# A change to a kernel

A Trainium2 kernel in raw Bass. Each change is traced through the code before it is run; then its result is given, and at the end why.

## The inputs

The reference program's inputs, by name, type and shape:

~~~text
L0_attn_x: float32 [2, 2048, 256]
L0_attn_ln1_w: float32 [256]
L0_attn_ln1_b: float32 [256]
L0_attn_q_w: float32 [64, 256]
L0_attn_q_b: float32 [64]
L0_attn_k_w: float32 [64, 256]
L0_attn_k_b: float32 [64]
L0_attn_v_w: float32 [256, 256]
L0_attn_v_b: float32 [256]
L0_attn_o_w: float32 [256, 256]
L0_attn_o_b: float32 [256]
L0_attn_ln2_w: float32 [256]
L0_attn_ln2_b: float32 [256]
L0_attn_f1_w: float32 [1024, 256]
L0_attn_f1_b: float32 [1024]
L0_attn_f2_w: float32 [256, 1024]
L0_attn_f2_b: float32 [256]
L0_ffn_gate_w: float32 [8, 256]
L0_ffn_w1: float32 [8, 1024, 256]
L0_ffn_b1: float32 [8, 1024]
L0_ffn_w2: float32 [8, 256, 1024]
L0_ffn_b2: float32 [8, 256]
L0_c: float32 [2, 256]
L0_wmod: float32 [256, 1536]
~~~

## The kernel

This version passes the check below. Parts that the changes do not touch are left out, as marked.

~~~python
from contextlib import ExitStack
import numpy as np
import concourse.bass as bass
from concourse import mybir
F32 = mybir.dt.float32
F32R = mybir.dt.float32r
BF16 = mybir.dt.bfloat16
I32 = mybir.dt.int32
U32 = mybir.dt.uint32
ALU = mybir.AluOpType
ACT = mybir.ActivationFunctionType
AX_X = mybir.AxisListType.X
P = 128
LN_EPS = 1e-5
ATTN_EPS = 1e-6
DVE_ROUND = 67
POOL_ROUND = 9
def adaln_moe_program(nc, x, c, wmod, wqk, qk_b, ln1_w, ln1_b, v_w, v_b, o_w, o_b, ln2_w, ln2_b,
                      f1, f1_b, f2, f2_b, gate, w1, b1, w2, b2, out):
    B, N, D = x.shape
    KD = D // P
    H = f1.shape[-1]
    MH = H // P
    E = w1.shape[0]
    T = B * N
    TT = 2
    NT = B * TT
    GB = TT * P
    GW = NT * P
    NG = N // GB
    NF = wqk.shape[-1] // 2
# ... lines 32 to 39 stand in the diff
        def sb(name, shape, dt=F32):
            return ctx.enter_context(nc.sbuf_tensor(name, shape, dt))
        at = {}
        def sb_marked(name, shape, dt=F32):
            t = sb(name, shape, dt)
            at[name] = nc.sbuf_base - int(np.prod(shape[1:])) * 4
            return t
        def sb_over(name, shape, under, off=0):
            return nc.alloc_sbuf_tensor_at(name, shape, F32, offset=at[under] + off)
# ... lines 49 to 54 left out
        up_hi = [sb(f"up_hi{s}", [P, KD, H], F32R) for s in (0, 1)]
        up_lo = [sb_marked(f"up_lo{s}", [P, KD, H], F32R) for s in (0, 1)]
# ... lines 57 to 68 left out
        gb_bc = sb("gb_bc", [P, 2, D])
# ... lines 70 to 74 left out
        b1_cur = sb("b1_cur", [P, MH])
        b2_cur = sb("b2_cur", [P, D])
        ones = sb("ones", [P, P])
        ident = sb("ident", [P, P])
# ... lines 79 to 82 left out
        slot_base = sb("slot_base", [P, E])
        neg_half = sb("neg_half", [P, NT])
        xa = sb("xa", [P, NT, D])
        hob = sb("hob", [P, NT, D])
        xn1 = sb("xn1", [P, NT, D])
        xt1_hi, xt1_lo = (sb(f"xt1_{s}", [P, KD, GW], F32R) for s in ("hi", "lo"))
        xt2_hi = sb_marked("xt2_hi", [P, KD, GW], F32R)
# ... lines 90 to 96 stand in the diff
        val = sb("val", [P, NT, DV])
        state = sb("state", [P, B, DV])
        h2 = sb("h2", [P, NT, D])
        xn2 = sb("xn2", [P, NT, D])
# ... lines 101 to 103 left out
        act_hi = sb_marked("act_hi", [P, MH, GW], F32R)
        act_lo = sb_marked("act_lo", [P, MH, GW], F32R)
        RING = 4
# ... lines 107 to 123 left out
        place = sb("place", [P, NT, E])
        place2 = sb("place2", [P, 2, NT, E])
        pos = sb("pos", [P, 2 * NT])
# ... lines 127 to 151 stand in the diff
        v_raw = x2[:, 0:2, :]
        o_raw = x2[:, 2:4, :]
        wqk_raw = res[:, 0, :].rearrange("p (k n) -> p k n", k=KD)
        wvo_raw = hob[:, 0:2, :]
        rep = sb_over("rep", [P, 8, P], "xt2_hi")
        cvec = sb("cvec", [P, KD, B])
        csig = sb("csig", [P, KD, B])
        TP = [bank("tp0"), bank("tp1")]
        AT = [bank("at0"), bank("at1"), bank("at2")]
        FF = [bank("ff0"), bank("ff1")]
        YP = bank("yp")
        mod_bank = [TP[0], TP[1], FF[0], FF[1], FF[0], FF[1]]
# ... lines 164 to 171 stand in the diff
                s[name] = sem(name)
            return s[name]
        for name in """ld_c ld_mod ld_mod_rest ld_vec ld_attn ld_ffn ld_first ld_rows consts mod_w mod_c silu_e silu_rep mod_mm mod_copied mod_ready
                prep_vec wvo_mm wvo_raw_ready wprep ffn_bias ffn_bias_mm bias_ready first_hi first_set pool_step dve_step
# ... lines 176 to 189 left out
        def alone(eng):
            eng.sem_inc(s["passed"], 1)
        def group_of(src, b, g):
            return src.rearrange("b (g t p) d -> b g p t d", t=TT, p=P)[b, g]
        def bc(ap, shape):
            return ap.broadcast_to(shape)
# ... lines 196 to 204 stand in the diff
            wmod_in = wmod.rearrange("(k p) n -> p k n", p=P)
            sp.dma_start(cvec[:], c).then_inc(s["ld_c"], 16)
# ... lines 207 to 248 left out
            store_x2(NG - 2)
            load_residual(NG - 1)
            store_x2(NG - 1)
            sp.wait_ge(s["h3_ready"], NG)
            sp.wait_ge(s["res_ready"], NG)
# ... lines 254 to 280 stand in the diff
            def product(dst, lhs, rhs, chunks):
                last = None
                for k in range(chunks):
                    lh, ll = lhs(k)
                    rh, rl = rhs(k)
                    pe.matmul(dst, lh, rh, start=(k == 0), stop=False)
# ... lines 287 to 293 stand in the diff
            def mod_products(n, b):
                for k in range(KD):
                    last = pe.matmul(mod_bank[2 * n + b][:], rep[:, B * k + b, :], wmod_raw[:, k, 512 * n:512 * n + 512],
                                     start=(k == 0), stop=(k == KD - 1))
                last.then_inc(s["mod_mm"], 1)
# ... lines 299 to 301 left out
            for k in range(KD):
                for n in range(KD):
                    last = pe.matmul(FF[1][:, D * k:D * k + D], v_raw[:, n, P * k:P * k + P], o_raw[:, n, :],
                                     start=(n == 0), stop=(n == KD - 1))
            last.then_inc(s["wvo_mm"], 1)
            pe.wait_ge(s["ld_vec"], 16 * 5)
            for k in range(KD):
                last = pe.matmul(YP[:, D:D + 1], wqk_raw[:, k, :], vec[:, LN1B.start + k:LN1B.start + k + 1],
# ... lines 310 to 314 left out
            for k in range(KD):
                last = pe.matmul(YP[:, 0:D], rep[:, 6 + k, :], o_raw[:, k, :], start=False, stop=(k == KD - 1))
            last.then_inc(s["wvo_mm"], 1)
# ... lines 318 to 321 left out
            def ffn_bias():
                pe.wait_ge(s["ld_ffn"], 16 * 6)
                for m in range(MH):
                    for k in range(KD):
                        last = pe.matmul(YP[:, F1B.start + m:F1B.start + m + 1], raw_up[:, k, P * m:P * m + P],
                                         vec[:, LN2B.start + k:LN2B.start + k + 1], start=(k == 0), stop=(k == KD - 1))
                last.then_inc(s["ffn_bias_mm"], 1)
            def transpose_group(src, banks, done):
                for k in range(KD):
                    for t in range(NT):
                        last = pe.transpose(banks[k][:, P * t:P * t + P], src[:, t, P * k:P * k + P], ident[:])
                    last.then_inc(s[done], 1)
# ... lines 334 to 345 left out
            def t3(g, A):
# ... lines 347 to 349 left out
                else:
                    pe.wait_ge(s["h2_ready"], NG)
                    pe.wait_ge(s["state_ready"], NG * B)
                transpose_group(h3, TP, "t3_done")
            def queries_keys(a):
                pe.wait_ge(s["t1_hi"], a * KD + KD)
                pe.wait_ge(s["t1_lo"], a * KD + KD)
                product(AT[0][:], lambda k: (wqk_hi[:, k, :], wqk_lo[:, k, :]),
                        lambda k: (xt1_hi[:, k, :], xt1_lo[:, k, :]), KD).then_inc(s["qk_done"], 1)
            def route(g):
                pe.wait_ge(s["t3_copied"], g * KD + KD)
                pe.wait_ge(s["x2_ready"], g * B + B)
                for t in range(NT):
                    for k in range(KD):
                        last = pe.matmul(YP[:, E * t:E * t + E], h3t[:, k, P * t:P * t + P], gate_sb[:, k, :],
                                         start=(k == 0), stop=(k == KD - 1))
                last.then_inc(s["gate_done"], 1)
            def values(a):
                for j in range(2):
                    for t in (2 * j, 2 * j + 1):
                        tok = slice(P * t, P * t + P)
                        last = product(AT[1 + j][:, D * (t % 2):D * (t % 2) + D],
# ... lines 372 to 374 left out
            def ffn_up(f, chunks, first=False):
                for m in chunks:
# ... lines 377 to 381 left out
                    hid = slice(P * m, P * m + P)
# ... lines 383 to 426 left out
            def carry(a, b):
                for t in range(TT):
                    last = pe.matmul(carry_bank[b][:, 0:DV], kt[:, TT * b + t, :], val[:, TT * b + t, :],
                                     start=(t == 0), stop=(t == TT - 1))
                last.then_inc(s["kv_done"], 1)
# ... lines 432 to 499 left out
            with pe.Fori(2, NG - 1) as i:
                iteration(i, True, True, True, True)
            iteration(NG - 1, True, True, True, False)
# ... lines 503 to 550 stand in the diff
            def step(ins):
# ... lines 552 to 558 stand in the diff
            def normed(kind, n, src, dst):
                act.wait_ge(s[SHIFTED[kind]], n + 1)
                for t in range(NT):
                    last = act.activation(dst[:, t, 0:D], src[:, t, 0:D], ACT.Identity, bias=shift[kind][:, t:t + 1],
                                          scale=rstd[kind][:, t:t + 1])
                    if t == TT - 1:
                        last.then_inc(s[NORMED[kind]], 1)
                last.then_inc(s[NORMED[kind]], 1)
# ... lines 567 to 584 left out
            def mod_copies(n):
                for b in range(B):
                    act.wait_ge(s["mod_mm"], 2 * n + b + 1)
                    act.activation(mod[:, b, 2 * n:2 * n + 2, :].rearrange("p j d -> p (j d)"), mod_bank[2 * n + b][:],
                                   ACT.Copy).then_inc(s["mod_copied"], 1)
# ... lines 590 to 593 left out
            def head(hi, banks, done, sem_out, base):
                for k in range(KD):
                    act.wait_ge(s[done], base + k + 1)
                    act.activation(hi[:, k, :], banks[k][:], ACT.Copy).then_inc(s[sem_out], 1)
            def gelu(f, chunks):
                for m in chunks:
                    act.wait_ge(s["ff1_done"], f * MH + m + 1)
                    act.wait_ge(s["act_split"], f * MH + max(0, m - RING + 1))
# ... lines 602 to 604 left out
            def iteration(i, A, F, G, NEXT, first=False):
# ... lines 606 to 610 left out
                if A:
                    act.wait_ge(s["elu_min"], i + 1)
                    act.activation(elu[:], elu[:], ACT.Exp).then_inc(s["elu_exp"], 1)
# ... lines 614 to 646 left out
                if A:
                    act.wait_ge(s["ff1_done"], i * MH)
# ... lines 649 to 656 left out
            iteration(NG - 1, True, True, True, False)
            iteration(NG, False, True, True, False)
            act.wait_ge(s["ld_first"], 32)
            act.activation(up_hi[0][:], first_up[:], ACT.Copy).then_inc(s["first_hi"], 1)
            act.activation(down_hi[0][:], first_down[:], ACT.Copy).then_inc(s["first_hi"], 1)
# ... lines 662 to 709 stand in the diff
            step(V.memset(kz[:], 0.0))
            step(V.memset(val[:, :, D:DV], 1.0))
            step(V.memset(neg_half[:], -0.5))
            step(V.memset(ones_bf[:], 1.0))
            step(V.memset(h3[:, :, META:ROW], 0.0))
# ... lines 715 to 729 left out
            for n, src in enumerate((LN1B, VB)):
                for k in range(KD):
                    V.tensor_scalar(rep[:, 4 + 2 * n + k, :], ones[:], vec[:, src.start + k:src.start + k + 1], None,
                                    ALU.mult).then_inc(s["prep_vec"], 1)
            def norm_stats(kind, n, src):
# ... lines 735 to 742 left out
                V.tensor_scalar(neg_mean[kind][:], mv[kind][:, :, 0], -1.0, None, ALU.mult).then_inc(s[VE[kind]], 1)
                V.tensor_scalar(ve[kind][:], mv[kind][:, :, 1], LN_EPS, None, ALU.add).then_inc(s[VE[kind]], 1)
# ... lines 745 to 758 left out
            def modulate(rows_, n, normed, one_plus, shift_row, done):
# ... lines 760 to 764 left out
                for b in range(B):
                    part = rows_[:, TT * b:TT * b + TT, 0:D]
                    last = V.tensor_tensor(part, part, mod[:, b, shift_row:shift_row + 1, :].broadcast_to([P, TT, D]),
                                           ALU.add)
                last.then_inc(s[done], 1)
            stats_x(0)
            for b in range(B):
                dve.wait_ge(s["mod_mm"], b + 1)
                step(V.tensor_copy(mod[:, b, SA, :], mod_bank[b][:, 0:D]))
                V.tensor_scalar(mod[:, b, CA, :], mod_bank[b][:, D:2 * D], 1.0, None, ALU.add).then_inc(s["mod_ready"], 1)
            def floor_gate(row, scratch, done):
# ... lines 776 to 782 left out
                V.scalar_tensor_tensor(g, g, 0.25, scratch, ALU.max, ALU.mult).then_inc(s[done], 1)
# ... lines 784 to 933 left out
            def iteration(i, A, F, G, NEXT, first=False):
# ... lines 935 to 953 left out
                if first:
                    dve.wait_ge(s["ffn_bias_mm"], 1)
                    V.tensor_tensor(f1b[:], f1b[:], YP[:, F1B], ALU.add).then_inc(s["bias_ready"], 1)
# ... lines 957 to 1011 left out
            with dve.Fori(2, NG - 1) as i:
                base[0] = (i - 2) * DVE_ROUND
                iteration(i, True, True, True, True)
            assert steps[0] - start == DVE_ROUND, steps[0] - start
            base[0] = (NG - 4) * DVE_ROUND
# ... lines 1017 to 1103 stand in the diff
            G_ = nc.gpsimd
            steps = [0]
            base = [0]
            def step(ins):
                steps[0] += 1
# ... lines 1109 to 1115 stand in the diff
            step(G_.memset(below[:], 1.0))
            step(G_.memset(pad_rows[:], 0.0))
            settle()
            step(G_.affine_select(out=ident[:], in_=ident[:], compare_op=ALU.not_equal, fill=1.0, base=0,
# ... lines 1120 to 1123 left out
            step(G_.affine_select(out=below[:], in_=below[:], compare_op=ALU.is_gt, fill=0.0, base=0,
                                  pattern=[[1, P]], channel_multiplier=-1))
            step(G_.iota(expert_id[:], pattern=[[1, E]], base=0, channel_multiplier=0,
                         allow_small_or_imprecise_dtypes=True))
            step(G_.iota(slot_base[:], pattern=[[CAP, E]], base=0, channel_multiplier=0,
# ... lines 1129 to 1135 stand in the diff
            G_.memset(e2[:], 0.0).then_inc(s["pads_ready"], 1)
            pool.drain().then_inc(s["consts"], 1)
            def power(kind, n):
# ... lines 1139 to 1144 left out
            def modulate(dst, one_plus, shift, done):
# ... lines 1146 to 1149 left out
                for b in range(B):
                    part = dst[:, TT * b:TT * b + TT, 0:D]
                    last = G_.tensor_tensor(part, part, mod[:, b, shift:shift + 1, :].broadcast_to([P, TT, D]), ALU.add)
                last.then_inc(s[done], 1)
# ... lines 1154 to 1169 left out
            def residual(a):
# ... lines 1171 to 1178 left out
                G_.tensor_tensor(res[:], res[:], h2[:], ALU.add).then_inc(s["res_ready"], 1)
            def load_up(e):
                G_.dma_start(raw_up[:], w1[e].rearrange("(k p) n -> p k n", p=P)).then_inc(s["up_loaded"], 16)
            def load_down(e):
                G_.dma_start(raw_down[:], w2[e].rearrange("(m p) n -> p m n", p=P)).then_inc(s["down_loaded"], 16)
            def iteration(i, A, F, G, NEXT, first=False):
# ... lines 1185 to 1199 left out
                if G and not F:
                    pool.wait_ge(s["gate_done"], NG)
# ... lines 1202 to 1204 left out
            pool.wait_ge(s["dve_step"], 7)
# ... lines 1206 to 1222 left out
            iteration(NG, False, True, True, False)
            pool.wait_ge(s["act_split"], NG * MH)
            load_down(1)
            iteration(NG + 1, False, False, True, False)
# ... lines 1227 to 1232 stand in the diff
                                      bass.IndirectOffsetOnAxis(ap=skip_u[:, 0:1], axis=0),
                                      pad_rows[:, t, 0:D], None, bounds_check=T - 1, oob_is_err=False,
                                      compute_op=ALU.add).then_inc(s["summed"], 16)
            pool.wait_ge(s["first_set"], 2)
            G_.memset(e2[:], 0.0).then_inc(s["down_ready"], 1)
# ... lines 1238 to 1247 stand in the diff
                        .then_inc(s["down_hi_ready"], 1)
                    pool.wait_ge(s["up_ready"], e + 2)
                    alone(pool)
# ... lines 1251 to 1254 left out
                    G_.tensor_tensor(down_lo[o][:], raw_down[:], down_hi[o][:].bitcast(F32), ALU.subtract) \
                        .then_inc(s["down_ready"], 1)
# ... lines 1257 to 1272 stand in the diff
def kernel(**inputs):
    import concourse.bacc as bacc
# ... lines 1275 to 1313 left out
~~~

## The check

Each version is built for the chip and then run in the instruction-level simulator with its race detector on. The run must end, and the outputs must be finite and agree with the reference within bounds. A version can fail by a data race, a semaphore race, a deadlock, NaN or inf, wrong values, a read of memory that it has not written, or a refusal by the build. The simulator fills memory that was never written with NaN and refuses most reads of bytes that still belong to an earlier tile.

## Change 1, to the kernel above

~~~diff
--- before.py
+++ after.py
@@ -32,8 +32,8 @@
     DV = D + 2
     META = D
     ROW = D + 8
-    TR = 2 * P
-    CAP = T + TR
+    TWO, THREE = 2, 3
+    CAP = T + THREE * P
     assert B == 2 and KD == 2 and MH == 8 and E == 8 and 2 * NF == P and NG >= 4
     slots = nc.dram_tensor("slots", (E * CAP, ROW), F32, kind="Internal").ap()
     with ExitStack() as ctx:
@@ -90,7 +90,7 @@
         xt2_lo = sb("xt2_lo", [P, KD, GW], F32R)
         h3t = raw_up[:, 0, :].rearrange("p (k n) -> p k n", k=KD)
         probs = raw_up[:, 1, 0:2 * 384].rearrange("p (b n) -> p b n", b=B)
-        elu = sb("elu", [P, GW])
+        elu = sb_marked("elu", [P, GW])
         qk = sb("qk", [P, GW])
         kz = sb("kz", [P, GW])
         kt = sb("kt", [P, NT, P])
@@ -127,25 +127,26 @@
         pos_u = sb("pos_u", [P, 2 * NT], U32)
         next_slot = sb("next_slot", [P, E])
         token = sb("token", [P, NT])
-        cnt_f = sb("cnt_f", [P, 3, E])
-        cnt_i = sb("cnt_i", [P, 3, E], I32)
-        table = sb("table", [P, 3, E], I32)
-        rows = hob[:, :, :].rearrange("p t d -> p (t d)")[:, 0:2 * ROW].rearrange("p (t r) -> p t r", t=2)
-        pad_rows = sb("pad_rows", [P, 2, ROW])
+        COUNT, PAIRS, ODD, UNITS, ALL, HALF = range(6)
+        cnt_f = sb("cnt_f", [P, 6, E])
+        cnt_i = sb("cnt_i", [P, 4, E], I32)
+        table = sb("table", [P, 4, E], I32)
+        rows = hob[:, :, :].rearrange("p t d -> p (t d)")[:, 0:THREE * ROW].rearrange("p (t r) -> p t r", t=THREE)
+        pad_rows = sb("pad_rows", [P, THREE, ROW])
         skip_u = sb("skip_u", [P, 1], U32)
-        meta = sb("meta", [P, 2, 8])
+        meta = sb("meta", [P, THREE, 8])
         cur_e = sb("cur_e", [P, 1])
-        is_e = sb("is_e", [P, 2, 2])
-        w_two = sb("w_two", [P, 2, 2])
-        w_row = sb("w_row", [P, 2])
-        tok_u = sb("tok_u", [P, 2], U32)
-        g_row = xn2[:, 0:2, :]
-        y = xn1[:, 0:2, :]
-        r_ring = h2[:, :, :].rearrange("p t d -> p (t d)").rearrange("p (r n) -> p r n", n=TR)
-        r_hi = act_hi[:, :, 0:TR]
-        r_lo = act_lo[:, :, 0:TR]
-        rt_hi = xt1_hi[:, :, 0:TR]
-        rt_lo = xt1_lo[:, :, 0:TR]
+        is_e = sb("is_e", [P, THREE, 2])
+        w_two = sb("w_two", [P, THREE, 2])
+        w_row = sb("w_row", [P, THREE])
+        tok_u = sb("tok_u", [P, THREE], U32)
+        g_row = xn2[:, 0:THREE, :]
+        y = xn1[:, 0:THREE, :]
+        r_ring = sb_over("r_ring", [P, RING, THREE * P], "elu")
+        r_hi = act_hi[:, :, 0:THREE * P]
+        r_lo = act_lo[:, :, 0:THREE * P]
+        rt_hi = xt1_hi[:, :, 0:THREE * P]
+        rt_lo = xt1_lo[:, :, 0:THREE * P]
         wmod_raw = sb_over("wmod_raw", [P, KD, 6 * D], "act_lo")
         first_up = sb_over("first_up", [P, KD, H], "up_lo0")
         first_down = sb_over("first_down", [P, MH, D], "down_lo0")
@@ -164,8 +165,8 @@
         F1B = slice(D + 8, D + 8 + MH)
         down_bank = [FF[0], FF[1], AT[0], YP]
         carry_bank = [TP[1], YP]
-        up_bank = [FF[0], FF[1], AT[0], AT[1]]
-        y_bank = [YP, AT[2]]
+        up_bank = {TWO: [FF[0], FF[1], AT[0], AT[1]], THREE: [FF[0], FF[1], AT[0]]}
+        y_bank = [YP, AT[2], AT[1]]
         s = {}
         def S(name):
             if name not in s:
@@ -196,9 +197,20 @@
         def flat(ap):
             return ap
         def pad(eng, e):
-            n = eng.value_load(table[0:1, 0, e:e + 1], min_val=0, max_val=T)
-            eng.dma_start(slots[bass.ds(n + e * CAP, TR), :].rearrange("(s p) r -> p s r", p=P),
+            n = eng.value_load(table[0:1, COUNT, e:e + 1], min_val=0, max_val=T)
+            eng.dma_start(slots[bass.ds(n + e * CAP, THREE * P), :].rearrange("(s p) r -> p s r", p=P),
                           pad_rows[:]).then_inc(s["padded"], 16)
+        def expert(eng, e):
+            pairs = eng.value_load(table[0:1, PAIRS, bass.ds(e, 1)], min_val=0, max_val=T // (TWO * P))
+            odd = eng.value_load(table[0:1, ODD, bass.ds(e, 1)], min_val=0, max_val=1)
+            units = eng.value_load(table[0:1, UNITS, bass.ds(e, 1)], min_val=2, max_val=2 + 2 * T // P + 3 * E)
+            return pairs, odd, units
+        def tiles_of(eng, pairs, odd, units, tile):
+            with eng.If(pairs > 0):
+                with eng.Fori(0, pairs) as i:
+                    tile(units + i * TWO, TWO, i)
+            with eng.If(odd > 0):
+                tile(units + pairs * TWO, THREE, pairs)
         block = ctx.enter_context(nc.Block())
         @block.sync
         def _(sp):
@@ -254,27 +266,32 @@
             for e in range(E):
                 sp.dma_start(b2_all[:, e // 4, e % 4, :], b2[e].partition_broadcast(P)).then_inc(s["b2_loaded"], 16)
             sp.wait_ge(s["table_ready"], 1)
-            sp.wait_ge(s["pads_ready"], 3)
+            sp.wait_ge(s["pads_ready"], 4)
             for e in range(E // 2):
                 pad(sp, e)
             sp.wait_ge(s["padded"], 16 * E)
             sp.wait_ge(s["scattered"], 16 * 2 * NT * NG)
             sp.wait_ge(s["x2_stored"], 16 * B * NG)
+            def load_rows(e, u, width, i):
+                sp.wait_ge(s["rt_done"], u)
+                alone(sp)
+                sp.wait_ge(s["meta_read"], u)
+                alone(sp)
+                for t in range(width):
+                    if t == TWO:
+                        sp.wait_ge(s["rows_loaded"], u * 16 + TWO * 16)
+                        alone(sp)
+                    sp.dma_start(rows[:, t, :], slots[bass.ds(e * CAP + i * (TWO * P) + t * P, P), :]) \
+                        .then_inc(s["rows_loaded"], 16)
             with sp.Fori(0, E) as e:
-                tiles = sp.value_load(table[0:1, 1, bass.ds(e, 1)], min_val=1, max_val=T // TR)
-                first = sp.value_load(table[0:1, 2, bass.ds(e, 1)], min_val=1, max_val=2 * T // TR + E)
-                with sp.Fori(0, tiles) as i:
-                    sp.wait_ge(s["rt_done"], first + i)
-                    sp.wait_ge(s["meta_read"], first + i)
-                    sp.dma_start(rows, slots[bass.ds(e * CAP + i * TR, TR), :].rearrange("(s p) r -> p s r", p=P)) \
-                        .then_inc(s["rows_loaded"], 16)
-            tiles = sp.value_load(table[0:1, 1, E - 1:E], min_val=1, max_val=T // TR)
-            first = sp.value_load(table[0:1, 2, E - 1:E], min_val=1, max_val=2 * T // TR + E)
-            sp.wait_ge(s["rt_done"], first + tiles)
-            sp.wait_ge(s["meta_read"], first + tiles)
-            sp.dma_start(rows, slots[0:TR, :].rearrange("(s p) r -> p s r", p=P)).then_inc(s["rows_loaded"], 16)
-            sp.wait_ge(s["summed"], (first + tiles) * 32)
-            sp.wait_ge(s["rows_loaded"], (first + tiles) * 16 + 16)
+                pairs, odd, units = expert(sp, e)
+                tiles_of(sp, pairs, odd, units, lambda u, width, i: load_rows(e, u, width, i))
+            pairs, odd, units = expert(sp, E - 1)
+            end = units + pairs * TWO + odd * THREE
+            load_rows(0, end, TWO, 0)
+            sp.wait_ge(s["summed"], end * 16)
+            alone(sp)
+            sp.wait_ge(s["rows_loaded"], end * 16 + 32)
             alone(sp)
         @block.tensor
         def _(pe):
@@ -287,7 +304,7 @@
                     pe.matmul(dst, lh, rl, start=False, stop=False)
                     last = pe.matmul(dst, ll, rh, start=False, stop=(k == chunks - 1))
                 return last
-            for name, per_tile in (("rt_done", 1), ("l1_done", MH), ("l2_done", 2)):
+            for name, per_tile in (("rt_done", TWO), ("l1_done", TWO * MH), ("l2_done", TWO)):
                 pe.sem_inc(s[name], per_tile)
             pe.wait_ge(s["ld_mod"], 16)
             pe.wait_ge(s["silu_rep"], KD * B)
@@ -503,48 +520,60 @@
             iteration(NG, False, True, True, False)
             iteration(NG + 1, False, False, True, False)
             pe.drain().then_inc(s["phase1_over"], 1)
-            def rows_back(g):
-                pe.wait_ge(s["rows_loaded"], g * 16 + 16)
-                pe.wait_ge(s["rt_lo_done"], g)
+            def rows_back(u):
+                pe.wait_ge(s["rows_loaded"], u * 16 + TWO * 16)
+                pe.wait_ge(s["rt_lo_done"], u)
                 for k in range(KD):
-                    for t in range(2):
-                        last = pe.transpose(TP[0][:, TR * k + P * t:TR * k + P * t + P], rows[:, t, P * k:P * k + P], ident[:])
+                    for t in range(TWO):
+                        last = pe.transpose(TP[0][:, P * (TWO * k + t):P * (TWO * k + t) + P],
+                                            rows[:, t, P * k:P * k + P], ident[:])
+                last.then_inc(s["rt_done"], TWO)
+            def third_back(u):
+                pe.wait_ge(s["rows_loaded"], u * 16 + THREE * 16)
+                pe.wait_ge(s["rt_lo_done"], u)
+                for k in range(KD):
+                    last = pe.transpose(TP[1][:, P * k:P * k + P], rows[:, TWO, P * k:P * k + P], ident[:])
                 last.then_inc(s["rt_done"], 1)
-            def expert_up(g, w):
-                pe.wait_ge(s["rt_hi_done"], g + 1)
-                pe.wait_ge(s["rt_lo_done"], g + 1)
+            def expert_up(u, width, w):
+                pe.wait_ge(s["rt_hi_done"], u + width)
+                pe.wait_ge(s["rt_lo_done"], u + width)
+                banks = up_bank[width]
                 for m in range(MH):
-                    pe.wait_ge(s["relu_done"], g * MH + max(0, m - 3))
+                    pe.wait_ge(s["relu_done"], u * MH + width * max(0, m - len(banks) + 1))
+                    if m == len(up_bank[THREE]):
+                        pe.wait_ge(s["y_ready"], u)
                     hid = slice(P * m, P * m + P)
-                    product(up_bank[m % 4][:, 0:TR], lambda k: (up_hi[w][:, k, hid], up_lo[w][:, k, hid]),
-                            lambda k: (rt_hi[:, k, :], rt_lo[:, k, :]), KD).then_inc(s["l1_done"], 1)
-            def expert_down(g, w):
-                pe.wait_ge(s["y_ready"], g * 2)
-                for t in range(2):
+                    product(banks[m % len(banks)][:, 0:P * width], lambda k: (up_hi[w][:, k, hid], up_lo[w][:, k, hid]),
+                            lambda k: (rt_hi[:, k, 0:P * width], rt_lo[:, k, 0:P * width]), KD) \
+                        .then_inc(s["l1_done"], width)
+            def expert_down(u, width, w):
+                pe.wait_ge(s["y_ready"], u)
+                for t in range(width):
                     for m in range(MH):
                         if t == 0:
-                            pe.wait_ge(s["r_split"], g * MH + m + 1)
+                            pe.wait_ge(s["r_split"], u * MH + width * (m + 1))
                         dst = y_bank[t][:, 0:D]
                         row = slice(P * t, P * t + P)
                         pe.matmul(dst, r_hi[:, m, row], down_hi[w][:, m, :], start=(m == 0), stop=False)
                         pe.matmul(dst, r_hi[:, m, row], down_lo[w][:, m, :], start=False, stop=False)
                         last = pe.matmul(dst, r_lo[:, m, row], down_hi[w][:, m, :], start=False, stop=(m == MH - 1))
                     last.then_inc(s["l2_done"], 1)
+            def expert_tile(u, width, w):
+                if width == THREE:
+                    third_back(u)
+                expert_up(u, width, w)
+                rows_back(u + width)
+                expert_down(u, width, w)
             pe.wait_ge(s["table_ready"], 1)
             pe.wait_ge(s["phase1_over"], 5)
-            rows_back(1)
+            rows_back(TWO)
             with pe.Fori(0, E // 2) as pair:
                 for w in (0, 1):
-                    tiles = pe.value_load(table[0:1, 1, bass.ds(pair * 2 + w, 1)], min_val=1, max_val=T // TR)
-                    first = pe.value_load(table[0:1, 2, bass.ds(pair * 2 + w, 1)], min_val=1, max_val=2 * T // TR + E)
+                    pairs, odd, units = expert(pe, pair * 2 + w)
                     pe.wait_ge(s["up_ready"], pair * 2 + w + 1)
                     pe.wait_ge(s["down_ready"], pair * 2 + w + 1)
                     alone(pe)
-                    with pe.Fori(0, tiles) as i:
-                        g = first + i
-                        expert_up(g, w)
-                        rows_back(g + 1)
-                        last = expert_down(g, w)
+                    tiles_of(pe, pairs, odd, units, lambda u, width, i: expert_tile(u, width, w))
         @block.scalar
         def _(act):
             steps = [0]
@@ -552,7 +581,7 @@
                 steps[0] += 1
                 ins.then_inc(s["act_step"], 1)
                 act.wait_ge(s["act_step"], steps[0])
-            for name, per_tile in (("rt_hi_done", 1), ("relu_done", MH)):
+            for name, per_tile in (("rt_hi_done", TWO), ("relu_done", TWO * MH)):
                 act.sem_inc(s[name], per_tile)
             act.wait_ge(s["ld_c"], 16)
             act.activation(csig[:], cvec[:], ACT.Exp, scale=-1.0).then_inc(s["silu_e"], 1)
@@ -662,48 +691,54 @@
             iteration(NG + 1, False, False, True, False)
             act.drain().then_inc(s["phase1_over"], 1)
             act.wait_ge(s["table_ready"], 1)
-            act.wait_ge(s["pads_ready"], 3)
+            act.wait_ge(s["pads_ready"], 4)
             for e in range(E // 2, E):
                 pad(act, e)
             act.wait_ge(s["phase1_over"], 5)
-            def rows_head(g):
-                act.wait_ge(s["rt_done"], g + 1)
-                act.activation(rt_hi, TP[0][:].rearrange("p (k n) -> p k n", k=KD), ACT.Copy) \
-                    .then_inc(s["rt_hi_done"], 1)
-            rows_head(1)
+            def rows_head(u):
+                act.wait_ge(s["rt_done"], u + TWO)
+                act.activation(rt_hi[:, :, 0:TWO * P], TP[0][:].rearrange("p (k n) -> p k n", k=KD), ACT.Copy) \
+                    .then_inc(s["rt_hi_done"], TWO)
+            def expert_tile(u, width):
+                if width == THREE:
+                    act.wait_ge(s["rt_done"], u + THREE)
+                    act.activation(rt_hi[:, :, TWO * P:THREE * P], TP[1][:, 0:KD * P].rearrange("p (k n) -> p k n", k=KD),
+                                   ACT.Copy).then_inc(s["rt_hi_done"], 1)
+                act.wait_ge(s["l2_done"], u)
+                banks = up_bank[width]
+                for m in range(MH):
+                    src = banks[m % len(banks)][:, 0:P * width]
+                    act.wait_ge(s["l1_done"], u * MH + width * (m + 1))
+                    act.wait_ge(s["r_split"], u * MH + width * max(0, m - RING + 1))
+                    act.activation(r_ring[:, m % RING, 0:P * width], src, ACT.Relu, bias=b1_cur[:, m:m + 1])
+                    act.activation(r_hi[:, m, 0:P * width], src, ACT.Relu, bias=b1_cur[:, m:m + 1]) \
+                        .then_inc(s["relu_done"], width)
+                rows_head(u + width)
+            rows_head(TWO)
             with act.Fori(0, E // 2) as pair:
                 for w in (0, 1):
                     e = pair * 2 + w
-                    tiles = act.value_load(table[0:1, 1, bass.ds(e, 1)], min_val=1, max_val=T // TR)
-                    first = act.value_load(table[0:1, 2, bass.ds(e, 1)], min_val=1, max_val=2 * T // TR + E)
+                    pairs, odd, units = expert(act, e)
                     act.wait_ge(s["up_loaded"], e * 16 + 16)
                     act.activation(up_hi[1 - w][:], raw_up[:], ACT.Copy).then_inc(s["up_hi_ready"], 1)
-                    act.wait_ge(s["relu_done"], first * MH)
+                    act.wait_ge(s["relu_done"], units * MH)
                     act.activation(b1_cur[:], b1_all[:, bass.ds(e, 1), :].rearrange("p e m -> p (e m)"), ACT.Copy) \
                         .then_inc(s["act_step"], 1)
                     act.wait_ge(s["act_step"], e + 1)
-                    with act.Fori(0, tiles) as i:
-                        g = first + i
-                        act.wait_ge(s["l2_done"], g * 2)
-                        for m in range(MH):
-                            act.wait_ge(s["l1_done"], g * MH + m + 1)
-                            act.wait_ge(s["r_split"], g * MH + max(0, m - RING + 1))
-                            act.activation(r_ring[:, m % RING, :], up_bank[m % 4][:, 0:TR], ACT.Relu,
-                                           bias=b1_cur[:, m:m + 1])
-                            act.activation(r_hi[:, m, :], up_bank[m % 4][:, 0:TR], ACT.Relu, bias=b1_cur[:, m:m + 1]) \
-                                .then_inc(s["relu_done"], 1)
-                        rows_head(g + 1)
+                    alone(act)
+                    tiles_of(act, pairs, odd, units, lambda u, width, i: expert_tile(u, width))
         @block.vector
         def _(dve):
             steps = [0]
             base = [0]
-            def step(ins):
-                steps[0] += 1
-                ins.then_inc(s["dve_step"], 1)
+            def step(ins, n=1):
+                steps[0] += n
+                ins.then_inc(s["dve_step"], n)
             def settle():
                 dve.wait_ge(s["dve_step"], base[0] + steps[0])
             V = nc.vector
-            for name, per_tile in (("meta_read", 1), ("r_split", MH), ("rt_lo_done", 1), ("y_ready", 2), ("up_ready", 1)):
+            for name, per_tile in (("meta_read", TWO), ("r_split", TWO * MH), ("rt_lo_done", TWO), ("y_ready", TWO),
+                                   ("up_ready", 1)):
                 dve.sem_inc(s[name], per_tile)
             V.memset(ones[:], 1.0).then_inc(s["mod_c"], 1)
             step(V.memset(state[:], 0.0))
@@ -1017,87 +1052,104 @@
             iteration(NG - 1, True, True, True, False)
             iteration(NG, False, True, True, False)
             iteration(NG + 1, False, False, True, False)
-            step(V.tensor_tensor(cnt_f[:, 0, :], next_slot[:], slot_base[:], ALU.subtract))
-            settle()
-            step(V.tensor_scalar(cnt_f[:, 1, :], cnt_f[:, 0, :], float(TR - 1), None, ALU.add))
-            settle()
-            step(V.tensor_copy(cnt_i[:, 0:2, :], cnt_f[:, 0:2, :]))
-            settle()
-            step(V.tensor_single_scalar(cnt_i[:, 2, :], cnt_i[:, 1, :], TR.bit_length() - 1, ALU.logical_shift_right))
-            settle()
-            step(V.tensor_copy(cnt_f[:, 1, :], cnt_i[:, 2, :]))
-            settle()
-            step(V.tensor_scalar(cnt_f[:, 1, :], cnt_f[:, 1, :], 1.0, None, ALU.max))
-            step(V.memset(cnt_f[:, 2, 0:1], 1.0))
-            settle()
+            step(V.tensor_tensor(cnt_f[:, COUNT, :], next_slot[:], slot_base[:], ALU.subtract))
+            settle()
+            step(V.tensor_scalar(cnt_f[:, ALL, :], cnt_f[:, COUNT, :], float(P - 1), None, ALU.add))
+            settle()
+            step(V.tensor_copy(cnt_i[:, 0, :], cnt_f[:, ALL, :]))
+            settle()
+            step(V.tensor_single_scalar(cnt_i[:, 1, :], cnt_i[:, 0, :], P.bit_length() - 1, ALU.logical_shift_right))
+            settle()
+            step(V.tensor_copy(cnt_f[:, ALL, :], cnt_i[:, 1, :]))
+            settle()
+            step(V.tensor_scalar(cnt_f[:, ALL, :], cnt_f[:, ALL, :], float(TWO), None, ALU.max))
+            settle()
+            step(V.tensor_copy(cnt_i[:, 2, :], cnt_f[:, ALL, :]))
+            settle()
+            step(V.tensor_single_scalar(cnt_i[:, 3, :], cnt_i[:, 2, :], 1, ALU.logical_shift_right))
+            settle()
+            step(V.tensor_copy(cnt_f[:, HALF, :], cnt_i[:, 3, :]))
+            step(V.memset(cnt_f[:, UNITS, 0:1], float(TWO)))
+            settle()
+            step(V.tensor_scalar(cnt_f[:, PAIRS, :], cnt_f[:, HALF, :], -2.0, None, ALU.mult))
+            settle()
+            step(V.tensor_tensor(cnt_f[:, ODD, :], cnt_f[:, ALL, :], cnt_f[:, PAIRS, :], ALU.add))
+            settle()
+            step(V.tensor_tensor(cnt_f[:, PAIRS, :], cnt_f[:, HALF, :], cnt_f[:, ODD, :], ALU.subtract))
             for e in range(1, E):
-                step(V.tensor_tensor(cnt_f[:, 2, e:e + 1], cnt_f[:, 2, e - 1:e], cnt_f[:, 1, e - 1:e], ALU.add))
-                settle()
-            V.tensor_copy(table[:], cnt_f[:]).then_inc(s["table_ready"], 1)
+                step(V.tensor_tensor(cnt_f[:, UNITS, e:e + 1], cnt_f[:, UNITS, e - 1:e], cnt_f[:, ALL, e - 1:e], ALU.add))
+                settle()
+            V.tensor_copy(table[:], cnt_f[:, 0:4, :]).then_inc(s["table_ready"], 1)
             step(V.memset(cur_e[:], -1.0))
             settle()
             dve.drain().then_inc(s["phase1_over"], 1)
             dve.wait_ge(s["table_ready"], 1)
             dve.wait_ge(s["phase1_over"], 5)
             dve.wait_ge(s["b2_loaded"], 16 * E)
-            def rows_rest(g):
-                dve.wait_ge(s["rt_hi_done"], g + 1)
-                V.tensor_tensor(rt_lo, TP[0][:].rearrange("p (k n) -> p k n", k=KD), rt_hi.bitcast(F32),
-                                ALU.subtract).then_inc(s["rt_lo_done"], 1)
-            def take_meta(g):
-                dve.wait_ge(s["rows_loaded"], g * 16 + 16)
-                V.tensor_copy(meta[:], rows[:, :, META:ROW]).then_inc(s["meta_read"], 1)
-            take_meta(1)
-            rows_rest(1)
+            def rows_rest(u):
+                dve.wait_ge(s["rt_hi_done"], u + TWO)
+                V.tensor_tensor(rt_lo[:, :, 0:TWO * P], TP[0][:].rearrange("p (k n) -> p k n", k=KD),
+                                rt_hi[:, :, 0:TWO * P].bitcast(F32), ALU.subtract).then_inc(s["rt_lo_done"], TWO)
+            def take_meta(u):
+                dve.wait_ge(s["rows_loaded"], u * 16 + TWO * 16)
+                V.tensor_copy(meta[:, 0:TWO, :], rows[:, 0:TWO, META:ROW]).then_inc(s["meta_read"], TWO)
+            def expert_tile(e, u, width):
+                base[0] = (NG - 4) * DVE_ROUND + e * HEAD + (u - TWO) * UNIT
+                before = steps[0]
+                if width == THREE:
+                    dve.wait_ge(s["rt_hi_done"], u + THREE)
+                    V.tensor_tensor(rt_lo[:, :, TWO * P:THREE * P], TP[1][:, 0:KD * P].rearrange("p (k n) -> p k n", k=KD),
+                                    rt_hi[:, :, TWO * P:THREE * P].bitcast(F32), ALU.subtract) \
+                        .then_inc(s["rt_lo_done"], 1)
+                    dve.wait_ge(s["rows_loaded"], u * 16 + THREE * 16)
+                    V.tensor_copy(meta[:, TWO, :], rows[:, TWO, META:ROW]).then_inc(s["meta_read"], 1)
+                for m in range(MH):
+                    dve.wait_ge(s["relu_done"], u * MH + width * (m + 1))
+                    V.tensor_tensor(r_lo[:, m, 0:P * width], r_ring[:, m % RING, 0:P * width],
+                                    r_hi[:, m, 0:P * width].bitcast(F32), ALU.subtract).then_inc(s["r_split"], width)
+                dve.wait_ge(s["summed"], u * 16)
+                dve.wait_ge(s["meta_read"], u + width)
+                step(V.tensor_scalar(is_e[:, 0:width], meta[:, 0:width, 0:2], cur_e[:, 0:1], None, ALU.is_equal), width - 1)
+                settle()
+                step(V.tensor_tensor(w_two[:, 0:width], is_e[:, 0:width], meta[:, 0:width, 2:4], ALU.mult), width - 1)
+                settle()
+                step(V.tensor_reduce(w_row[:, 0:width], w_two[:, 0:width], AX_X, ALU.add))
+                step(V.tensor_copy(tok_u[:, 0:width], meta[:, 0:width, 4]))
+                for t in range(width):
+                    step(V.scalar_tensor_tensor(g_row[:, t, :], gb_bc[:, 1, :], meta[:, t, 5:6],
+                                                gb_bc[:, 0, :], ALU.mult, ALU.add))
+                rows_rest(u + width)
+                settle()
+                take_meta(u + width)
+                for t in range(width):
+                    dve.wait_ge(s["l2_done"], u + t + 1)
+                    step(V.tensor_tensor(y[:, t, :], y_bank[t][:, 0:D], b2_cur[:], ALU.add))
+                    settle()
+                    V.scalar_tensor_tensor(y[:, t, :], y[:, t, :], w_row[:, t:t + 1], g_row[:, t, :],
+                                           ALU.mult, ALU.mult).then_inc(s["y_ready"], 1)
+                assert steps[0] - before == width * UNIT, steps[0] - before
+                steps[0] = before
+            take_meta(TWO)
+            rows_rest(TWO)
             done_before = steps[0]
-            HEAD, TILE = 2, 8
+            HEAD, UNIT = 2, 4
             with dve.Fori(0, E // 2) as pair:
                 for w in (0, 1):
                     e = pair * 2 + w
-                    tiles = dve.value_load(table[0:1, 1, bass.ds(e, 1)], min_val=1, max_val=T // TR)
-                    first = dve.value_load(table[0:1, 2, bass.ds(e, 1)], min_val=1, max_val=2 * T // TR + E)
+                    pairs, odd, units = expert(dve, e)
                     dve.wait_ge(s["up_hi_ready"], e + 1)
                     V.tensor_tensor(up_lo[1 - w][:], raw_up[:], up_hi[1 - w][:].bitcast(F32), ALU.subtract) \
                         .then_inc(s["up_ready"], 1)
-                    base[0] = (NG - 4) * DVE_ROUND + e * HEAD + (first - 1) * TILE
+                    base[0] = (NG - 4) * DVE_ROUND + e * HEAD + (units - TWO) * UNIT
                     before = steps[0]
-                    dve.wait_ge(s["y_ready"], first * 2)
+                    dve.wait_ge(s["y_ready"], units)
                     step(V.tensor_copy(b2_cur[:], mod[:, bass.ds(e // 4, 1), bass.ds(e % 4, 1), :]
                                        .rearrange("p b j d -> p (b j d)")))
                     step(V.tensor_scalar(cur_e[:], cur_e[:], 1.0, None, ALU.add))
                     settle()
                     alone(dve)
                     assert steps[0] - before == HEAD
-                    with dve.Fori(0, tiles) as i:
-                        g = first + i
-                        base[0] = (NG - 4) * DVE_ROUND + e * HEAD + (g - 1) * TILE
-                        before = steps[0]
-                        for m in range(MH):
-                            dve.wait_ge(s["relu_done"], g * MH + m + 1)
-                            V.tensor_tensor(r_lo[:, m, :], r_ring[:, m % RING, :], r_hi[:, m, :].bitcast(F32),
-                                            ALU.subtract).then_inc(s["r_split"], 1)
-                        dve.wait_ge(s["summed"], g * 32)
-                        dve.wait_ge(s["meta_read"], g + 1)
-                        step(V.tensor_scalar(is_e[:], meta[:, :, 0:2], cur_e[:, 0:1], None, ALU.is_equal))
-                        settle()
-                        step(V.tensor_tensor(w_two[:], is_e[:], meta[:, :, 2:4], ALU.mult))
-                        settle()
-                        step(V.tensor_reduce(w_row[:], w_two[:], AX_X, ALU.add))
-                        step(V.tensor_copy(tok_u[:], meta[:, :, 4]))
-                        for t in range(2):
-                            step(V.scalar_tensor_tensor(g_row[:, t, :], gb_bc[:, 1, :], meta[:, t, 5:6],
-                                                        gb_bc[:, 0, :], ALU.mult, ALU.add))
-                        rows_rest(g + 1)
-                        settle()
-                        take_meta(g + 1)
-                        for t in range(2):
-                            dve.wait_ge(s["l2_done"], g * 2 + t + 1)
-                            step(V.tensor_tensor(y[:, t, :], y_bank[t][:, 0:D], b2_cur[:], ALU.add))
-                            settle()
-                            V.scalar_tensor_tensor(y[:, t, :], y[:, t, :], w_row[:, t:t + 1], g_row[:, t, :],
-                                                   ALU.mult, ALU.mult).then_inc(s["y_ready"], 1)
-                        assert steps[0] - before == TILE, steps[0] - before
-                        steps[0] = before
+                    tiles_of(dve, pairs, odd, units, lambda u, width, i: expert_tile(e, u, width))
                     steps[0] = done_before
         @block.gpsimd
         def _(pool):
@@ -1109,7 +1161,7 @@
                 ins.then_inc(s["pool_step"], 1)
             def settle():
                 pool.wait_ge(s["pool_step"], base[0] + steps[0])
-            pool.sem_inc(s["rows_loaded"], 16)
+            pool.sem_inc(s["rows_loaded"], TWO * 16)
             for t in (ident,):
                 step(G_.memset(t[:], 0.0))
             step(G_.memset(causal[:], 1.0))
@@ -1129,7 +1181,7 @@
                          allow_small_or_imprecise_dtypes=True))
             step(G_.iota(token[:].rearrange("p (b t) -> p b t", b=B), pattern=[[N, B], [P, TT]], base=0,
                          channel_multiplier=1, allow_small_or_imprecise_dtypes=True))
-            for t in range(2):
+            for t in range(THREE):
                 G_.memset(pad_rows[:, t, META + 4:META + 5], float(T)).then_inc(s["pads_ready"], 1)
             step(G_.iota(skip_u[:], pattern=[[0, 1]], base=T, channel_multiplier=0))
             settle()
@@ -1227,6 +1279,14 @@
             pool.drain().then_inc(s["phase1_over"], 2)
             pool.wait_ge(s["phase1_over"], 5)
             pool.wait_ge(s["table_ready"], 1)
+            def sum_rows(u, width):
+                for t in range(width):
+                    pool.wait_ge(s["y_ready"], u + t + 1)
+                    alone(pool)
+                    G_.indirect_dma_start(out.rearrange("b n d -> (b n) d"),
+                                          bass.IndirectOffsetOnAxis(ap=tok_u[:, t:t + 1], axis=0),
+                                          y[:, t, :], None, bounds_check=T - 1, oob_is_err=False,
+                                          compute_op=ALU.add).then_inc(s["summed"], 16)
             pool.wait_ge(s["x2_stored"], 16 * B * NG)
             for t in range(2):
                 G_.indirect_dma_start(out.rearrange("b n d -> (b n) d"),
@@ -1238,10 +1298,9 @@
             with pool.Fori(0, E // 2) as pair:
                 for w in (0, 1):
                     e = pair * 2 + w
-                    tiles = pool.value_load(table[0:1, 1, bass.ds(e, 1)], min_val=1, max_val=T // TR)
-                    first = pool.value_load(table[0:1, 2, bass.ds(e, 1)], min_val=1, max_val=2 * T // TR + E)
+                    pairs, odd, units = expert(pool, e)
                     pool.wait_ge(s["down_loaded"], e * 16 + 16)
-                    pool.wait_ge(s["l2_done"], first * 2)
+                    pool.wait_ge(s["l2_done"], units)
                     alone(pool)
                     o = 1 - w
                     G_.tensor_copy(down_hi[o][:, 0:MH // 2, :], raw_down[:, 0:MH // 2, :]) \
@@ -1257,16 +1316,9 @@
                     pool.wait_ge(s["down_ready"], e + 2)
                     alone(pool)
                     load_down((e + 2) % E)
-                    pool.wait_ge(s["summed"], first * 32)
+                    pool.wait_ge(s["summed"], units * 16)
                     alone(pool)
-                    with pool.Fori(0, tiles) as i:
-                        for t in range(2):
-                            pool.wait_ge(s["y_ready"], (first + i) * 2 + t + 1)
-                            alone(pool)
-                            G_.indirect_dma_start(out.rearrange("b n d -> (b n) d"),
-                                                  bass.IndirectOffsetOnAxis(ap=tok_u[:, t:t + 1], axis=0),
-                                                  y[:, t, :], None, bounds_check=T - 1, oob_is_err=False,
-                                                  compute_op=ALU.add).then_inc(s["summed"], 16)
+                    tiles_of(pool, pairs, odd, units, lambda u, width, i: sum_rows(u, width))
             pool.wait_ge(s["up_loaded"], 16 * (E + 1))
             pool.wait_ge(s["down_loaded"], 16 * (E + 1))
 OUT_SHAPE = (2, 2048, 256)
~~~

### Trace

1. Inventory in diff order.
   - Constants: `TR` gives way to `TWO, THREE`; CAP = 4096 + 384 = 4480.
   - `elu` becomes marked; `r_ring` moves from `h2` to an overlay at `elu`.
   - Count tables grow to COUNT/PAIRS/ODD/UNITS (plus ALL, HALF). `rows`, `pad_rows`, `meta`, `is_e`, `w_*`, `tok_u`, `g_row` and `y` go to three.
   - Banks: `up_bank` is a dict, `y_bank` gains AT[1], and TP[1] takes the third transpose.
   - `expert` and `tiles_of` add If plus Fori. SP gets `load_rows`, and the final waits move to units of 128 rows.
   - PE, ACT, DVE and Pool tile bodies take a width; `rt_*`, `l1_done`, `relu_done`, `r_split`, `l2_done`, `y_ready`, `meta_read`, `rows_loaded`, `summed` and `dve_step` count units.
   - `pads_ready` threshold goes 3 to 4, with three pad memsets.

2. Overlay. `r_ring` needs 4*384*4 = 6144 bytes. `elu`, `qk` and `kz`, declared in a row, are 2048 each, 6144 in all, so `kt` is untouched. ACT first writes it after `phase1_over` 5 (PE 1, ACT 1, DVE 1, Pool 2), each increment riding a drain. Phase-one use of those three is over by then.

3. Other shapes. `rows` uses 3*264 = 792 of `hob`'s 1024 elements. `xn1` and `xn2` have four slots, three used. `r_hi`, `rt_hi` and their lows take 384 of 512 columns. Net new SBUF is about 1.3 KB, mostly `pad_rows`; the total cannot be formed from the printed lines.

4. Table arithmetic. ALL = max(ceil(count/128), 2), HALF = ALL>>1, PAIRS temporarily -2*HALF, ODD = ALL-2*HALF, then PAIRS = HALF-ODD. ALL=2 gives 1/0; ALL=3 gives 0/1; ALL=5 gives 1/1 (2+3 units); ALL=32 gives 16/0. All lie inside the `value_load` bounds. UNITS starts at 2 and adds ALL; its bound 2+64+24 = 90 holds. The final PAIRS op has no settle of its own, but the settle after UNITS[1] covers it before `table` is copied. `cnt_f[:, 0:4]` is fully written.

5. Slots. A static upper bound for the third tile: 7*4480 + 16*256 + 2*128 + 128 = 35840 = E*CAP, just inside. Is any read slot unwritten? Reads reach at most count+127 rows or 256; the pad writes 384 rows from count, and with count 4096 it ends exactly at CAP. SP waits `padded` 16*E and `scattered` before reading. Pad rows carry token T, skipped by the bounds check.

6. `pads_ready`: three pad memsets plus the `e2` memset make 4, and both printed waiters ask 4. Whether a left-out line waits at 3 is not shown.

7. SP against PE, first tile, u=2. `rows_loaded` starts at 32; two DMAs bring 64; `rows_back(2)` and `take_meta(2)` wait 2*16+32 = 64, the full sum of both, as a DMA semaphore must be read. If width is 3, SP waits 64, then issues t=2, giving 80 = u*16+48, awaited by `third_back` and the third meta copy. The next tile u=5 starts from 80 = 5*16. With width 2, u=4 starts from 64. No partial count of a later DMA can satisfy an earlier wait, since t=2 is issued only after 64 and the next load needs `meta_read` >= u.

8. Reuse of `rows`. `load_rows(u)` waits `rt_done` >= u. `rt_done` starts 2, `rows_back(2)` makes 4; width 2: next u=4, satisfied by it. Width 3: next u=5, reached only after `third_back`. `meta_read` follows the same counts. Both readers are covered.

9. TP banks. `rows_back(u+width)` waits `rt_lo_done` >= u+width: 4 after `rows_rest(2)`, 5 after the third subtraction. That subtraction waits `rt_hi_done` >= u+3, so ACT has finished its TP[1] read. `third_back(u)` waits `rt_lo_done` >= u, which includes any earlier third. No two engines meet on TP[0] or TP[1].

10. Does the third head overwrite `rt_hi`/`rt_lo` under the previous `expert_up`? ACT waits `rt_done` >= u+3, incremented by a PE transpose issued after those matmuls, and matmuls complete in program order. DVE follows ACT.

11. Up banks. THREE rotates FF0, FF1, AT0: m=3 waits `relu_done` u*8+3, chunk 0 read. TWO rotates four: m=4 waits u*8+2. At m=0 the wait u*8 covers the previous tile whatever its width. AT[1] has a double role. A THREE tile reads it as y at t=2; the following TWO tile writes it at m=3 after `if m == len(up_bank[THREE])` waits `y_ready` >= u, which is the count after that read. Conversely, THREE writes AT[1] in `expert_down` after `r_split` u*8+24, hence after every earlier ReLU read. YP and AT[2] are held by `y_ready` >= u.

12. Ring. ACT m=4 waits `r_split` u*8+width; m=0 waits u*8. Initial values 16 match u=2. `r_hi` and `r_lo` overwrites: ACT waits `l2_done` >= u, initially 2, before writing; DVE's lows follow `relu_done`.

13. DVE steps. Count per tile: 2*(width-1) + 2 + width + width = 4*width, so 8 or 12, equal to `width * UNIT`. Base for expert e, tile u is `(NG - 4) * DVE_ROUND` + e*2+(u-2)*4, with `steps[0]` already holding this expert's HEAD. `steps[0]` is restored after each of the two traced bodies, so settle is exact on either path. `meta`'s third slot is overwritten after the prior tile's settle. The `then_inc` amounts of 2 or 3 on compute instructions: the Trainium skill speaks of compute semaphores stepping by 1, without showing a refusal of more. The kernel already attaches 2 to a Pool drain. This stays a small build risk.

14. Output. `summed` begins at 32 from the two skip scatters, equal to 2*16. Each tile adds width*16; DVE waits u*16 before rewriting `tok_u` and `y`. Across tiles the accumulating DMAs are therefore serialized, which read-modify-write needs; within a tile, one expert holds each token once.

15. Deadlock question. PE order in a tile: third, up, next rows, down. Next rows need SP: `rt_done` and `meta_read` >= u+width, where DVE's third meta is read at tile start, before anything needing `l2_done`. DVE's `rows_rest(u+width)` needs ACT's head, which needs PE's `rows_back`, issued before down. The new `y_ready` wait at m=3 concerns a tile whose down is already issued. No cycle. The tail `load_rows(0, end, TWO, 0)` feeds the last prefetch; SP ends at `rows_loaded` end*16+32 and `summed` end*16, both reachable.

16. Expert switches: `l2_done` >= units guards `down_hi[1-w]`, `relu_done` >= units*MH guards `b1_cur`, `y_ready` >= units guards `b2_cur`. Pool's `summed` wait becomes units*16. If blocks enclose Fori only when pairs > 0.

17. Weighing. No fault follows from the printed lines. The riskiest new access is the TWO tile's matmul into AT[1] after a THREE tile's output there, closed by `pe.wait_ge(s["y_ready"], u)`. Residual risk is an unseen `pads_ready` wait, the builder's handling of If or wide increments, and space. Forecast: it passes.

Verdict before the run: it passes the check (chance of passing: 80 in 100).

### Result

The version passed the check.

## Why change 1 passed

A near version failed with a semaphore race:

~~~text
SemaphoreRace: PE (I-1773) waits for semaphore $176 rows_loaded >= 192, which can be met by SP (I-344) (incremented it to 176), SP (I-351) (incremented it to 192) and also by SP (I-351) (incremented it to 192), SP (I-358) (incremented it to 208): on hardware the wait may pass after either.
~~~

From that version to this one:

~~~diff
--- before.py
+++ after.py
@@ -279,4 +279,7 @@
                 alone(sp)
                 for t in range(width):
+                    if t == TWO:
+                        sp.wait_ge(s["rows_loaded"], u * 16 + TWO * 16)
+                        alone(sp)
                     sp.dma_start(rows[:, t, :], slots[bass.ds(e * CAP + i * (TWO * P) + t * P, P), :]) \
                         .then_inc(s["rows_loaded"], 16)
~~~

The weakest place is `rows_loaded`: a THREE tile puts three DMAs on it, yet `rows_back(u)` and `take_meta(u)` wait only for the first two, `u * 16 + TWO * 16`. With all three in flight, the third can supply counts that belong to the first or second.

The near version's message shows this. PE waits for 192, which is `u * 16 + TWO * 16` at u = 10. From 160, three row loads reach 176, 192 and 208, so I-344, I-351 and I-358 are likely t = 0, 1 and 2. The wait could be met by the first two or by the last two, with row block 0 not landed.

The added lines, `if t == TWO:` with `sp.wait_ge(s["rows_loaded"], u * 16 + TWO * 16)`, keep t = 2 unissued until 192 is complete. Then 192 can only mean t = 0 and 1, and `third_back` at `u * 16 + THREE * 16` = 208 means all three. The next tile's loads are held by the `rt_done` and `meta_read` waits.

The deciding rule is in the message and in the Trainium skill's DMA page: DMAs in flight on one semaphore can fill each other's count, and one queue does not order their completion. By that page, the near version could read stale rows on a chip; not run.

The trace in hindsight. The forecast was right. Step 7 decided it: it put 64 before the third load and 80 after it for u = 2, and said t=2 "is issued only after 64", which is the near version's missing wait. Recounted and holding: 35840 slots, 90 as the UNITS bound, 4*width DVE steps, `u*8+3` and `u*8+2` for the up banks.

The pass settles, for build and simulator, the doubts of steps 3, 6 and 13: space, a left-out `pads_ready` wait, and `then_inc` of 2 or 3 on compute instructions. It does not settle the last for a chip. Step 2's claim that phase-one use of `elu`, `qk` and `kz` is over rests partly on left-out lines.

To carry over. When a transfer is split into several DMAs on one semaphore and a consumer waits for only some of them, check that no later DMA is issued before that partial total is complete.
